# A change to a kernel

A Trainium2 kernel in Tile for eight cores. Each change is traced through the code before it is run; then its result is given, and at the end why.

## The inputs

From the reference program:

~~~python
kernel_name = 'mk_macaron_d1_jaxref_r8_f65872'
~~~

The reference program's inputs, by name, type and shape, before any split over the cores:

~~~text
L0_attn_x: bfloat16 [16, 256, 128]
L0_attn_context: bfloat16 [2, 256, 96]
L0_attn_Wq: bfloat16 [128, 1024]
L0_attn_Wk: bfloat16 [96, 1024]
L0_attn_Wv: bfloat16 [96, 1024]
L0_attn_Wout: bfloat16 [1024, 128]
L0_attn_bout: bfloat16 [128]
L0_ffn_gate_w: bfloat16 [8, 128]
L0_ffn_gate_b: bfloat16 [8]
L0_ffn_expert_bias: bfloat16 [8]
L0_ffn_w1: bfloat16 [8, 128, 512]
L0_ffn_b1: bfloat16 [8, 512]
L0_ffn_w2: bfloat16 [8, 512, 128]
L0_ffn_b2: bfloat16 [8, 128]
~~~

## The kernel

This version passes the check below.

~~~python
from contextlib import ExitStack
from itertools import islice
from concourse import mybir
import concourse.masks as masks
F32 = mybir.dt.float32
BF16 = mybir.dt.bfloat16
I32 = mybir.dt.int32
ALU = mybir.AluOpType
ACT = mybir.ActivationFunctionType
AX = mybir.AxisListType
P = 128
D = 128
NCH = 4
NE = 8
NFF = 4
H = 8
NK = 4
C = 96
LOGIT_SCALE = 1.5 * (128 ** -0.5)
GROUPS = [(0, 1), (2, 3)]
VST = 130
SAFE = (64.0 / 1.5) ** 2
CAP = 96
FLAG = 2
F16 = mybir.dt.float16
GV = 512 + NK * VST
CORES = ("core_a", "core_b", "hbm")
def input_shard_spec():
    return {
        "L0_attn_x": (CORES, None, None),
        "L0_attn_Wq": (None, CORES),
        "L0_attn_Wk": (None, CORES),
        "L0_attn_Wv": (None, CORES),
        "L0_attn_Wout": (CORES, None),
    }
def kernel(tc, ins, outs):
    nc = tc.nc
    g = lambda k: ins[k][tuple(slice(None) for _ in ins[k].shape)]
    out = outs[0]
    with ExitStack() as st:
        cp = st.enter_context(tc.sbuf_pool(name="const", bufs=1))
        wk = st.enter_context(tc.sbuf_pool(name="work", bufs=2))
        ps = st.enter_context(tc.psum_pool(name="ps", bufs=1))
        def big(shape, dt=F32):
            return ps.tile(shape, dt, name="big", tag="big", bufs=4)
        def yt(shape, dt=F32):
            return ps.tile(shape, dt, name="yt", tag="yt", bufs=2)
        def sm(shape, dt=F32):
            return ps.tile(shape, dt, name="sm", tag="sm", bufs=2)
        x_sb = cp.tile([P, NCH, D], BF16, name="x_sb")
        xv = g("L0_attn_x").flatten_outer_dims().rearrange("(p c) d -> p c d", c=NCH)
        nc.sync.dma_start(out=x_sb[:], in_=xv)
        w1s = cp.tile([P, NE, 512], BF16, name="w1s")
        w1 = cp.tile([P, NE, 512], BF16, name="w1")
        w2 = cp.tile([P, NE, NFF, D], BF16, name="w2")
        def load_w1(e, n):
            if e >= 4:
                v = g("L0_ffn_w1")[e:e + n].rearrange("e d f -> d e f")
                nc.sync.dma_start(out=w1s[1:, e:e + n, :], in_=v[1:])
                return
            nc.sync.dma_start(out=w1s[:, e:e + n, :], in_=g("L0_ffn_w1")[e:e + n].rearrange("e d f -> d e f"))
        def load_w0(e, n):
            v = g("L0_ffn_w1")[e:e + n].rearrange("e d f -> d e f")
            nc.sync.dma_start(out=w0r[1:, e - 4:e - 4 + n, :], in_=v[0:1].broadcast_to([P - 1, n, 512]))
        def load_w2(e, n):
            nc.sync.dma_start(out=w2[:, e:e + n], in_=g("L0_ffn_w2")[e:e + n].rearrange("e (p j) d -> p e j d", j=NFF))
        zer = cp.tile([P, P], BF16, name="zer")
        nc.vector.memset(zer[:], 0.0)
        gw = cp.tile([NE, D], BF16, name="gw")
        nc.scalar.dma_start(out=gw[:], in_=g("L0_ffn_gate_w"))
        gb = cp.tile([P, 2, NE], BF16, name="gb")
        ctx_n = cp.tile([P, NK, C], BF16, name="ctx_n")
        idb = cp.tile([P, P], BF16, name="idb")
        masks.make_identity(nc, idb[:])
        b1z = cp.tile([P, 512], BF16, name="b1z")
        nc.vector.memset(b1z[:], 0.0)
        nc.scalar.dma_start(out=b1z[0:NE, :], in_=g("L0_ffn_b1"))
        wv = cp.tile([C, D], BF16, name="wv")
        wo = cp.tile([P, D], BF16, name="wo")
        wkk = cp.tile([C, D], BF16, name="wkk")
        wq = cp.tile([P, D], BF16, name="wq")
        b1r = cp.tile([P, 512], BF16, name="b1r")
        w0r = cp.tile([P, 4, 512], BF16, name="w0r")
        nc.gpsimd.memset(b1r[:].bitcast(F32), 0.0)
        load_w1(0, 2)
        nc.sync.dma_start(out=ctx_n[:], in_=g("L0_attn_context").flatten_outer_dims().rearrange("(p k) c -> p k c", k=NK))
        nc.sync.dma_start(out=wq[:], in_=g("L0_attn_Wq"))
        nc.sync.dma_start(out=wkk[:], in_=g("L0_attn_Wk"))
        nc.sync.dma_start(out=wv[:], in_=g("L0_attn_Wv"))
        load_w1(2, 2)
        nc.sync.dma_start(out=wo[:], in_=g("L0_attn_Wout"))
        nc.sync.dma_start(out=b1r[0:1, :], in_=g("L0_ffn_b1")[3:4, :])
        load_w2(0, 2)
        load_w1(4, 2)
        load_w0(4, 2)
        nc.gpsimd.dma_start(out=gb[:, 0, :], in_=g("L0_ffn_gate_b")[None, :].broadcast_to([P, NE]))
        nc.gpsimd.dma_start(out=gb[:, 1, :], in_=g("L0_ffn_expert_bias")[None, :].broadcast_to([P, NE]))
        tri = cp.tile([P, P], BF16, name="tri")
        ecb = cp.tile([P, NE], BF16, name="ecb")
        iot = cp.tile([P, NE * CAP], F16, name="iot")
        jcol = cp.tile([P, NE], F32, name="jcol")
        idh = cp.tile([P, P], F16, name="idh")
        oneh = cp.tile([P, P], F16, name="oneh")
        frac = cp.tile([CAP, CAP], BF16, name="frac")
        nc.gpsimd.iota(iot[:], pattern=[[1, NE * CAP]], base=0, channel_multiplier=0, allow_small_or_imprecise_dtypes=True)
        masks.make_upper_triangular(nc, tri[:], val=1.0, diag=False)
        nc.gpsimd.iota(jcol[:], pattern=[[CAP, NE]], base=0, channel_multiplier=0, allow_small_or_imprecise_dtypes=True)
        nc.gpsimd.tensor_scalar(ecb[:], jcol[:], 1.0 / P, None, ALU.mult)
        b2 = cp.tile([NE, D], BF16, name="b2")
        b2r = cp.tile([CAP, NE, D], BF16, name="b2r")
        bo = cp.tile([P, D], BF16, name="bo")
        ones = cp.tile([P, P], BF16, name="ones")
        nc.vector.memset(ones[:], 1.0)
        eps = cp.tile([P, 1], F32, name="eps")
        nc.vector.memset(eps[:], 1e-5)
        pre = cp.tile([P, 4], BF16, name="pre")
        nc.scalar.activation(pre[:], ones[:, 0:4], ACT.Sqrt)
        mhalf = cp.tile([P, NCH], F32, name="mhalf")
        nc.vector.memset(mhalf[:], -0.5)
        gv = cp.tile([P, GV], BF16, name="gv")
        rank = cp.tile([P, NCH, NE], F32, name="rank")
        def more_consts():
            nc.gpsimd.tensor_copy(idh[:], idb[:])
            nc.gpsimd.memset(oneh[:], 1.0)
            nc.gpsimd.memset(frac[:], 0.0)
            nc.gpsimd.memset(frac[:64], 1.0 / 64)
            nc.gpsimd.iota(jcol[:], pattern=[[CAP, NE]], base=0, channel_multiplier=1, allow_small_or_imprecise_dtypes=True)
            nc.gpsimd.memset(gv[:, 512:].rearrange("p (k v) -> p k v", v=VST)[:, :, 128:130], 1.0)
        cmax = cp.tile([P, 4], F32, name="cmax")
        csum = cp.tile([P, 4], F32, name="csum")
        lg1 = cp.tile([P, NCH, NE], F32, name="lg1")
        amat = cp.tile([P, P], BF16, name="amat")
        ez = cp.tile([P, 4, P], BF16, name="ez")
        nc.vector.memset(ez[:], 0.0)
        gb32 = cp.tile([P, NE], F32, name="gb32")
        gwT = cp.tile([P, NE], BF16, name="gwT")
        sgw = cp.tile([P, NE], F32, name="sgw")
        every = cp.tile([P, 8, GV], BF16, name="every")
        def fold_mm(e):
            f_p = big([P, 512])
            nc.tensor.matmul(f_p[:], amat[:], w1s[:, e, :], start=True, stop=e >= 3)
            if e < 3:
                nc.tensor.matmul(f_p[:], ez[:, e, :], b1z[:], start=False, stop=True)
            return f_p
        def fold_w1(e, f_p=None):
            if e >= 4:
                nc.vector.tensor_tensor(w1[:, e, :], w1s[:, e, :], w0r[:, e - 4, :], ALU.subtract)
                return
            f_p = f_p or fold_mm(e)
            if e < 2:
                nc.scalar.copy(w1[:, e, :], f_p[:])
            elif e == 2:
                nc.vector.tensor_copy(w1[:, e, :], f_p[:])
            else:
                nc.vector.tensor_tensor(w1[:, e, :], f_p[:], b1r[:], ALU.add)
        micro = []
        def tick():
            if micro and next(micro[0], micro) is micro:
                micro.clear()
        class Phase:
            stats = None
            parts = None
        def norm_stats(S, mv, rs):
            n, cs, x = S.n, S.cs, S.x
            stats = S.stats
            if stats is None:
                stats = wk.tile([P, n, 6], F32, name="stats")
                for i, c in enumerate(cs):
                    nc.vector.bn_stats(stats[:, i, :], x[:, c, :])
            for i, c in enumerate(cs):
                nc.vector.bn_aggr(mv[:, i, :], stats[:, i, :])
            S.mv, S.rs = mv, rs
            ve = wk.tile([P, n], F32, name="ve")
            if S is SA or S is SB:
                nc.scalar.activation(ve[:], mv[:, :, 1], ACT.Sqrt, bias=eps[:])
                return ve
            nc.vector.tensor_scalar(ve[:], mv[:, :, 1], 1e-5, None, ALU.add)
            nc.gpsimd.tensor_tensor(rs, ve[:], mhalf[:, 0:n], ALU.pow)
        def norm_rows(S, one=False, eng=nc.vector):
            n, cs, x, mv, rs = S.n, S.cs, S.x, S.mv, S.rs
            f = 1 if one else 0
            if S.hi is None:
                S.hi = wk.tile([P, n, D], BF16, name="hi")
                if one:
                    nc.gpsimd.memset(S.hi[:, :, 0:1], 1.0)
            for i, c in enumerate(cs):
                eng.tensor_scalar(S.hi[:, i, f:], x[:, c, f:], mv[:, i, 0:1], rs[:, i:i + 1], ALU.subtract, ALU.mult)
        def act_rows(S, nmr):
            for i, c in enumerate(S.cs):
                nc.scalar.activation(S.hi[:, i, 1:], S.x[:, c, 1:], ACT.Identity, bias=nmr[:, i:i + 1], scale=S.rs[:, i:i + 1])
        def norm_T(S):
            n = S.n
            t_p = sm([P, n * P], BF16)
            for i in range(n):
                nc.tensor.transpose(t_p[:, i * P:(i + 1) * P], S.hi[:, i, :], idb[:])
            S.t_p = t_p
        def norm_hiT(S):
            S.hiT = wk.tile([P, S.n * P], BF16, name="hiT")
            nc.vector.tensor_copy(S.hiT[:], S.t_p[:])
        def norm_steps(S, one=False, eng=nc.vector):
            S.hi = None
            mv = wk.tile([P, S.n, 2], F32, name="mv")
            rs = wk.tile([P, S.n], F32, name="rs")
            norm_stats(S, mv, rs[:])
            yield
            norm_rows(S, one=one, eng=eng)
            yield
            norm_T(S)
            norm_hiT(S)
            yield
        def split_x(S, eng):
            x = S.x[:, S.cs[0]:S.cs[-1] + 1, :]
            S.parts = wk.tile([P, 2, S.n, D], BF16, name="parts")
            eng.tensor_copy(S.parts[:, 0], x)
            eng.tensor_tensor(S.parts[:, 1], x, S.parts[:, 0], ALU.subtract)
        def gate_steps(S, low):
            n, cs, x = S.n, S.cs, S.x
            a = slice(cs[0], cs[-1] + 1)
            sh = [P, n, NE]
            T = lambda name, shape=sh, dt=F32: wk.tile(shape, dt, name=f"{name}{n}")
            if low and S.parts is None:
                split_x(S, nc.vector)
            m = 1 + low
            xT = T("xT", [P, m * n * P], BF16)
            for k in range(m):
                t_p = sm([P, n * P], BF16)
                for i, c in enumerate(cs):
                    r = S.parts[:, k, i, :] if low else x[:, c, :]
                    nc.tensor.transpose(t_p[:, i * P:(i + 1) * P], r, idb[:])
                h = slice(k * n * P, (k + 1) * n * P)
                if S is TA or k == 1:
                    nc.vector.tensor_copy(xT[:, h], t_p[:])
                else:
                    nc.scalar.copy(xT[:, h], t_p[:])
                yield
            lg_p = sm(sh)
            for i in range(n):
                for k in range(i, m * n, n):
                    nc.tensor.matmul(lg_p[:, i, :], xT[:, k * P:(k + 1) * P], gwT[:], start=k == i, stop=k + n >= m * n)
            yield
            mv, rs = S.mv, S.rs
            ms = T("ms") if low else S.ms
            if low:
                nc.vector.tensor_tensor(ms[:], sgw[:, None, :].broadcast_to(sh), mv[:, :, 0:1].broadcast_to(sh), ALU.mult)
            l0 = T("l0")
            nc.vector.tensor_tensor(l0[:], lg_p[:], ms[:], ALU.subtract)
            yield
            if low:
                S.lg = T("lg")[:]
            else:
                S.lg = lg1[:, a, :]
            for i in range(n):
                nc.vector.scalar_tensor_tensor(S.lg[:, i, :], l0[:, i, :], rs[:, i:i + 1], gb32[:], ALU.mult, ALU.add)
            yield
            mx = T("mx", [P, n])
            nc.vector.tensor_reduce(mx[:], S.lg, op=ALU.max, axis=AX.X)
            yield
            S.oh = T("oh", sh, BF16)
            nc.vector.tensor_tensor(S.oh[:], S.lg, mx[:, :, None].broadcast_to(sh), ALU.is_ge)
            yield
        def route_steps(S, r):
            n, oh = S.n, S.oh
            sh = [P, n, NE]
            T = lambda name, shape=sh, dt=F32: wk.tile(shape, dt, name=f"{name}{n}")
            pos = sm(sh)
            nc.tensor.matmul(pos[:], ones[:], ecb[:, None, :].broadcast_to(sh), start=True, stop=False)
            nc.tensor.matmul(pos[:, 1::2, :], ones[:], oh[:, 0::2, :], start=False, stop=False)
            nc.tensor.matmul(pos[:], tri[:], oh[:], start=False, stop=True)
            ct = (yt if S is SA or S is SB else sm)([P, n // 2, NE])
            nc.tensor.matmul(ct[:], ones[:], oh[:, 0::2, :], start=True, stop=False)
            nc.tensor.matmul(ct[:], ones[:], oh[:, 1::2, :], start=False, stop=True)
            yield
            p1 = T("p1")
            nc.vector.tensor_tensor(p1[:], pos[:], oh[:], ALU.mult)
            yield
            sl = T("sl", [P, n])
            nc.vector.tensor_reduce(sl[:], p1[:], op=ALU.add, axis=AX.X)
            dg = T("dg", [P, n, P], F16)
            for i in range(n):
                nc.gpsimd.tensor_scalar(dg[:, i, :], idh[:], sl[:, i:i + 1], None, ALU.mult)
            yield
            S.pd = T("pd", [P, n, NE * CAP], BF16)
            for i in range(n):
                nc.vector.tensor_scalar(S.pd[:, i, :], iot[:], sl[:, i:i + 1], None, ALU.is_equal)
                yield
            nc.vector.tensor_reduce(cmax[:, r:r + 1], ct[:], op=ALU.max, axis=AX.XY)
            nc.vector.tensor_reduce(csum[:, r:r + 1], ct[:], op=ALU.add, axis=AX.XY)
            yield
            sr_p = sm([P, n * P])
            nc.tensor.matmul(sr_p[:], oneh[:], dg[:].rearrange("p n t -> p (n t)"), start=True, stop=True)
            sr = T("sr", [P, n * P], F16)
            nc.scalar.copy(sr[:], sr_p[:])
            yield
            S.pc = T("pc", [P, NE, n * P], BF16)
            for e in range(NE):
                nc.vector.tensor_scalar(S.pc[:, e, :], sr[:], jcol[:, e:e + 1], None, ALU.is_equal)
                yield
        class Sparse:
            def __init__(self, R, i0, S, acc, dst, pe_b2=False, last=yt):
                self.bank = last
                self.R, self.i0, self.S, self.acc, self.dst = R, i0, S, acc, dst
                self.pe_b2, self.then = pe_b2, None
                self.xg, self.hs, self.ys, self.c_p = {}, {}, {}, {}
            def disp(self, q):
                xg_p = big([P, 4, CAP])
                for i in range(2):
                    nc.tensor.matmul(xg_p[:].rearrange("p e s -> p (e s)"), self.S.hi[:, i, :], self.R.pd[:, self.i0 + i, q * 4 * CAP:(q + 1) * 4 * CAP], start=i == 0, stop=i == 1)
                xg = self.xg[q] = wk.tile([P, 4, CAP], BF16, name="xg", bufs=4)
                nc.scalar.copy(xg[:], xg_p[:])
            def head(self, e):
                hs = self.hs[e] = wk.tile([P, NFF, CAP], BF16, name="hs", bufs=4)
                h_p = big([P, NFF, CAP])
                for j in range(NFF):
                    nc.tensor.matmul(h_p[:, j, :], w1[:, e, :].rearrange("d (p j) -> d j p", j=NFF)[:, j, :], self.xg[e // 4][:, e % 4, :], start=True, stop=True)
                nc.scalar.activation(hs[:], h_p[:], ACT.Relu)
            def tail(self, e):
                q, k = divmod(e, 2)
                last = q == 3
                if k == 0 or last:
                    self.y_p = (self.bank if last else yt)([P, 2 - last, D])
                y = self.y_p[:CAP, k * (not last), :]
                hs = self.hs.pop(e)
                for j in range(NFF):
                    nc.tensor.matmul(y, hs[:, j, :], w2[:, e, j, :], start=j == 0, stop=j == NFF - 1 and not self.pe_b2)
                if self.pe_b2:
                    nc.tensor.matmul(y, frac[:], b2r[:, e, :], start=False, stop=True)
                if last:
                    if k == 0:
                        self.ys[q] = wk.tile([P, 2, D], BF16, name="ys", bufs=8)
                    o = self.ys[q][:CAP, k, :]
                    if self.pe_b2:
                        nc.scalar.copy(o, y)
                    else:
                        nc.vector.tensor_tensor(o, y, b2r[:CAP, e, :], ALU.add)
                elif k == 1:
                    ys = self.ys[q] = wk.tile([P, 2, D], BF16, name="ys", bufs=8)
                    if self.pe_b2:
                        nc.scalar.copy(ys[:CAP], self.y_p[:CAP])
                        return
                    nc.vector.tensor_tensor(ys[:CAP], self.y_p[:CAP], b2r[:CAP, q * 2:(q + 1) * 2, :], ALU.add)
            def comb_part(self, i, e0, e1):
                if e0 == 0:
                    self.c_p[i] = big([P, D])
                t = self.i0 + i
                for e in range(e0, e1):
                    nc.tensor.matmul(self.c_p[i][:], self.R.pc[:CAP, e, t * P:(t + 1) * P], self.ys[e // 2][:CAP, e % 2, :], start=e == 0, stop=e == NE - 1)
                if e1 == NE:
                    self.comb_out(i)
            def comb(self, i):
                self.comb_part(i, 0, NE)
            def comb_both(self):
                for e0, e1 in ((0, 6), (6, NE)):
                    for i in range(2):
                        self.comb_part(i, e0, e1)
            def comb_out(self, i):
                c_p = self.c_p.pop(i)
                c = self.S.cs[i]
                nc.vector.scalar_tensor_tensor(self.dst(i), c_p[:], 0.5, self.S.x[:, c, :], ALU.mult, ALU.add)
                A = self.then
                if A is not None:
                    if i == 0:
                        A.stats = wk.tile([P, A.n, 6], F32, name="stats")
                    nc.vector.bn_stats(A.stats[:, i, :], self.dst(i))
        def ffn_setup(x, cs):
            S = Phase()
            S.x, S.cs, S.n = x, cs, len(cs)
            return S
        def onehot_T(S):
            N = S.n * P
            ot_p = sm([NE, N], BF16)
            for i in range(S.n):
                nc.tensor.transpose(ot_p[:, i * P:(i + 1) * P], S.ohb[:, i, :], idb[:])
            S.ohT = wk.tile([NE, N], BF16, name="ohT")
            nc.scalar.copy(S.ohT[:], ot_p[:])
        def add_b2(S, acc, first):
            b_p = sm([P, S.n, D])
            for i in range(S.n):
                nc.tensor.matmul(b_p[:, i, :], S.ohT[:, i * P:(i + 1) * P], b2[:], start=True, stop=True)
            if len(first) == S.n:
                a = slice(S.cs[0], S.cs[-1] + 1)
                nc.vector.tensor_tensor(acc[:, a, :], acc[:, a, :], b_p[:], ALU.add)
                return
            for i, c in enumerate(S.cs):
                src = acc if i in first else S.x
                nc.vector.tensor_tensor(acc[:, c, :], src[:, c, :], b_p[:, i, :], ALU.add)
        def ffn_main(S, acc, idx, dst=None, first=False, bias=(3, 5)):
            n = len(idx)
            N = n * P
            per = 512 // N
            tok = slice(idx[0] * P, (idx[-1] + 1) * P)
            def head(e):
                hs = wk.tile([P, NFF, N], BF16, name=f"hs{n}", bufs=3 if n > 1 else 4)
                for jj in range(0, NFF, per):
                    h_p = big([P, per, N])
                    for j in range(jj, jj + per):
                        nc.tensor.matmul(h_p[:, j - jj, :], w1[:, e, :].rearrange("d (p j) -> d j p", j=NFF)[:, j, :], S.hiT[:, tok], start=True, stop=True)
                    nc.scalar.activation(hs[:, jj:jj + per, :], h_p[:], ACT.Relu)
                return hs
            def tail(e, hs):
                y_p = yt([P, n, D])
                for i in range(n):
                    for j in range(NFF):
                        nc.tensor.matmul(y_p[:, i, :], hs[:, j, i * P:(i + 1) * P], w2[:, e, j, :], start=(j == 0), stop=(j == NFF - 1))
                for i, k in enumerate(idx):
                    c = S.cs[k]
                    src = S.x if first and e == 0 else acc
                    to = dst[:, i * D:(i + 1) * D] if (dst is not None and e == NE - 1) else acc[:, c, :]
                    nc.vector.scalar_tensor_tensor(to, y_p[:, i, :], S.ohh[:, k, e:e + 1], src[:, c, :], ALU.mult, ALU.add)
                if first and e == bias[0]:
                    onehot_T(S)
                if first and e == bias[1]:
                    add_b2(S, acc, idx)
            return head, tail
        def attn_phase(x, cs, acc):
            S = Phase()
            S.x, S.cs, S.n, S.acc = x, cs, len(cs), acc
            n, N = S.n, S.n * P
            def pro():
                a = slice(cs[0], cs[-1] + 1)
                yield from norm_steps(S, eng=nc.vector if cs[0] == 0 else nc.gpsimd)
                nc.gpsimd.tensor_tensor(acc[:, a, :], x[:, a, :], bo[:, None, :].broadcast_to([P, n, D]), ALU.add)
                yield
            def head(h):
                ex = wk.tile([P, NK, N], BF16, name="ex", bufs=3)
                for kk in range(0, NK, 2):
                    s_p = big([P, 2, N])
                    for k in (kk, kk + 1):
                        nc.tensor.matmul(s_p[:, k - kk, :], every[:, h, k * P:(k + 1) * P], S.hiT[:], start=True, stop=True)
                    nc.scalar.activation(ex[:, kk:kk + 2, :], s_p[:], ACT.Exp, scale=LOGIT_SCALE)
                return ex
            def tail(h, ex):
                o_p = yt([P, n, 256])
                for i in range(n):
                    for k in range(NK):
                        nc.tensor.matmul(o_p[:, i, 0:129], ex[:, k, i * P:(i + 1) * P], every[:, h, 512 + k * VST:512 + k * VST + 129], start=(k == 0), stop=(k == NK - 1))
                yield
                tick()
                rc = wk.tile([P, n, 1], F32, name="rc")
                nc.vector.reciprocal(rc[:], o_p[:, :, 128:129])
                tick()
                for i, c in enumerate(cs):
                    nc.vector.scalar_tensor_tensor(acc[:, c, :], o_p[:, i, 0:128], rc[:, i, :], acc[:, c, :], ALU.mult, ALU.add)
                    tick()
            return pro(), (head, tail), S
        safe = cp.tile([P, 1], F32, name="safe")
        ctxT = cp.tile([C, NK * P], BF16, name="ctxT")
        wT = cp.tile([P, P + 2 * C], BF16, name="wT")
        qv = cp.tile([C, 2, P], BF16, name="qv")
        sq = cp.tile([P, 512], BF16, name="sq")
        def prep():
            t_p = sm([C, NK, P], BF16)
            for k in range(NK):
                nc.tensor.transpose(t_p[:, k, :], ctx_n[:, k, :], idb[:])
            nc.scalar.copy(ctxT[:], t_p[:].rearrange("c k p -> c (k p)"))
            yield
            t_p = big([P, P + 2 * C], BF16)
            nc.tensor.transpose(t_p[:, 0:P], wq[:], idb[:])
            nc.tensor.transpose(t_p[:, P:P + C], wkk[:], idb[:C, :C])
            nc.tensor.transpose(t_p[:, P + C:], wv[:], idb[:C, :C])
            yield
            nc.vector.tensor_copy(wT[:], t_p[:])
            yield
            m_p = sm([C, 2, P])
            nc.tensor.matmul(m_p[:, 0, :], wT[:, P:P + C], wT[:, 0:P], start=True, stop=True)
            nc.tensor.matmul(m_p[:, 1, :], wT[:, P + C:], wo[:], start=True, stop=True)
            nc.vector.tensor_copy(qv[:], m_p[:])
            yield
            gg_p = big([P, 512])
            nc.tensor.matmul(gg_p[:], qv[:, 0, :], ctxT[:], start=True, stop=True)
            nc.scalar.copy(gv[:, 0:512], gg_p[:])
            vo_p = big([P, NK, D])
            for k in range(NK):
                nc.tensor.matmul(vo_p[:, k, :], ctxT[:, k * P:(k + 1) * P], qv[:, 1, :], start=True, stop=True)
            nc.scalar.copy(gv[:, 512:].rearrange("p (k v) -> p k v", v=VST)[:, :, 0:128], vo_p[:])
            yield
            with tc.collective(replica_groups=[list(range(8))], shared_outs=[every[:]], sems=1) as cc:
                (recv,) = cc.sems
                cc.remote_dma_broadcast_einops(every[:], gv[:], remote_sem=recv, repeat="R p f -> S p R f")
                yield
                cc.wait_inc(recv, 16, acquire=[every[:]])
            yield
            nc.gpsimd.tensor_tensor(sq[:], gv[:, 0:512], gv[:, 0:512], ALU.mult)
            yield
            n_p = big([P, 512])
            nc.tensor.matmul(n_p[:], ones[:], sq[:], start=True, stop=True)
            nm = cp.tile([P, 1], F32, name="nm")
            nc.vector.tensor_reduce(nm[:], n_p[:], op=ALU.max, axis=AX.X)
            nc.vector.tensor_scalar(safe[:], nm[:], SAFE, None, ALU.is_le)
            yield
        NG = len(GROUPS)
        x1 = [cp.tile([P, NCH, D], F32, name=f"x1_{i}") for i in range(NG)]
        x2 = [cp.tile([P, NCH, D], F32, name=f"x2_{i}") for i in range(NG)]
        x3 = [cp.tile([P, NCH, D], F32, name=f"x3_{i}") for i in range(NG)]
        mine = [cp.tile([P, 2 * D + FLAG * (i == 0)], BF16, name=f"mine_{i}") for i in range(NG)]
        fulls = [cp.tile([P, 8, 2 * D + FLAG * (i == 0)], BF16, name=f"full_{i}") for i in range(NG)]
        PARTS = [(0, slice(0, P))] + [(1, slice(q, q + P // 4)) for q in range(0, P, P // 4)]
        SA, SB = (ffn_setup(x_sb, cs) for cs in GROUPS)
        TA, TB = (ffn_setup(x2[i], cs) for i, cs in enumerate(GROUPS))
        attn = [attn_phase(x1[i], cs, x2[i]) for i, cs in enumerate(GROUPS)]
        def out_rows(c):
            return mine[c // 2][:, c % 2 * D:(c % 2 + 1) * D]
        F1 = [Sparse(S, 0, S, x1[i], lambda j, i=i: x1[i][:, 2 * i + j, :]) for i, S in enumerate((SA, SB))]
        F2 = [Sparse(S, 0, S, x3[i], lambda j, i=i: out_rows(2 * i + j), i == 0, (yt, sm)[i]) for i, S in enumerate((TA, TB))]
        F1[0].then = attn[0][2]
        def sparse_pro(S, r):
            S.hi = None
            mv = wk.tile([P, S.n, 2], F32, name="mv")
            rs = wk.tile([P, S.n], F32, name="rs")
            gate = gate_steps(S, True)
            split_x(S, nc.gpsimd)
            norm_stats(S, mv, rs[:])
            norm_rows(S, one=True, eng=nc.gpsimd)
            yield
            yield from gate
            yield from route_steps(S, r)
        def advance(gen, k=1):
            for _ in range(k):
                if next(gen, StopIteration) is StopIteration:
                    return
        def exhaust(gen):
            for _ in gen:
                pass
        def chain(*gs):
            for x in gs:
                yield from x
        E = mybir.EngineType
        wup = yt([P, P])
        def warm(k):
            for _ in range(k):
                nc.tensor.matmul(wup[:], zer[:], zer[:], start=True, stop=True)
        pr = prep()
        mv4 = cp.tile([P, NCH, 2], F32, name="mv4")
        rs4 = cp.tile([P, NCH], F32, name="rs4")
        for i, S in enumerate((SA, SB)):
            S.mv, S.rs = mv4[:, 2 * i:2 * i + 2, :], rs4[:, 2 * i:2 * i + 2]
        for S in (SA, SB):
            S.hi = wk.tile([P, S.n, D], BF16, name="hi")
            nc.vector.memset(S.hi[:, :, 0:1], 1.0)
        def late_loads():
            nc.gpsimd.memset(w0r[0:1].bitcast(F32), 0.0)
            load_w2(2, 2)
            load_w1(6, 2)
            nc.sync.dma_start(out=b2r[:], in_=g("L0_ffn_b2")[None, :, :].broadcast_to([CAP, NE, D]))
            load_w0(6, 2)
            load_w2(4, 2)
            load_w2(6, 2)
            nc.sync.dma_start(out=b2[:], in_=g("L0_ffn_b2"))
            nc.sync.dma_start(out=bo[:], in_=g("L0_attn_bout")[None, :].broadcast_to([P, D]))
        nmr = cp.tile([P, NCH], F32, name="nmr")
        route = [route_steps(S, i) for i, S in enumerate((SA, SB))]
        def top1(S, gate, consts):
            j = S.cs[0]
            ve = norm_stats(S, S.mv, S.rs)
            yield
            consts()
            S.ms = wk.tile([P, 2, NE], F32, name="ms2")
            nc.vector.tensor_tensor(S.ms[:], sgw[:, None, :].broadcast_to([P, 2, NE]), S.mv[:, :, 0:1].broadcast_to([P, 2, NE]), ALU.mult)
            next(gate)
            yield
            nc.vector.reciprocal(S.rs, ve[:])
            yield
            nm = nmr[:, j:j + 2]
            nc.vector.scalar_tensor_tensor(nm, S.mv[:, :, 0], -1.0, S.rs, ALU.mult, ALU.mult)
            yield
            next(gate)
            yield
            yield from gate
        def start():
            late_loads()
            nc.vector.tensor_copy(amat[:], idb[:])
            nc.vector.tensor_copy(ez[:, :, 0], idb[:, 0:4])
            nc.vector.memset(amat[0:1, :], -1.0)
            nc.vector.memset(amat[0:1, 0:1], 0.0)
            warm(20)
            g_p = yt([P, NE], BF16)
            nc.tensor.transpose(g_p[:], gw[:], idb[:NE, :NE])
            nc.scalar.copy(gwT[:], g_p[:])
            gates = [gate_steps(S, False) for S in (SA, SB)]
            s_p = yt([P, NE])
            def consts_a():
                nc.vector.tensor_copy(sgw[:], s_p[:])
            def consts_b():
                nc.vector.tensor_tensor(gb32[:], gb[:, 0, :], gb[:, 1, :], ALU.add)
            ta, tb = (top1(S, gate, f) for S, gate, f in zip((SA, SB), gates, (consts_a, consts_b)))
            next(gates[0])
            next(ta)
            next(gates[1])
            nc.tensor.matmul(s_p[:], ones[:], gwT[:], start=True, stop=True)
            next(tb)
            nc.gpsimd.dma_start(out=w1s[0:1, 4:, :], in_=g("L0_ffn_b1")[None, 4:NE, :])
            warm(2)
            next(ta)
            warm(4)
            advance(ta, 3)
            act_rows(SA, nmr[:, 0:2])
            next(tb)
            fold_w1(0)
            next(ta)
            next(tb)
            next(ta)
            next(tb)
            next(ta)
            next(tb)
            norm_rows(SB, one=True, eng=nc.gpsimd)
            more_consts()
            nc.gpsimd.iota(rank[:], pattern=[[0, NCH], [-1, NE]], base=NE, channel_multiplier=0, allow_small_or_imprecise_dtypes=True)
            ra, rb = route
            next(ra)
            next(tb)
            next(ra)
            next(tb)
            next(ra)
            next(tb)
            next(pr)
            fold_w1(1)
            next(pr)
            advance(ra, 2)
            F1[0].disp(0)
            F1[0].disp(1)
            next(pr)
            next(pr)
            fold_w1(2)
            next(rb)
            advance(rb, 2)
        fills = {}
        def at(u, gen, k=1):
            fills.setdefault(u, []).append((gen, k))
        def once(f, *a):
            f(*a)
            yield
        pending = []
        def run(u):
            for gen, k in fills.get(u, ()):
                advance(gen, k)
        pending = []
        def drain():
            t, a = pending.pop(0)
            exhaust(t(*a) or ())
        def flush():
            while pending:
                drain()
        def unit(name, lag, head, tail, k):
            r = head(k)
            pending.append((tail, (k,) if r is None else (k, r)))
            rest = None
            while len(pending) > lag:
                t, a = pending[0]
                rest = t(*a) if r is not None else None
                if rest is None:
                    break
                pending.pop(0)
                next(rest)
            run(f"{name}{k}m")
            if rest is not None:
                exhaust(rest)
            while len(pending) > lag:
                t, a = pending.pop(0)
                t(*a)
            while micro:
                tick()
            run(f"{name}{k}")
        def ffn_units(F, name, lag=2):
            for e in range(NE):
                unit(name, lag, F.head, F.tail, e)
        def attn_units(m, name):
            for h in range(H):
                unit(name, 1, *m, h)
        pros = [a[0] for a in attn]
        rt = [sparse_pro(S, 2 + i) for i, S in enumerate((TA, TB))]
        for u, e in ((0, 3), (1, 4), (2, 5), (3, 6), (4, 7)):
            at(f"F1A{u}", once(fold_w1, e))
        at("F1A0", route[0])
        at("F1A0", pr)
        at("F1A1", route[1], 3)
        at("F1A2", pr)
        ra, rb = route
        at("F1A3", ra, 4)
        at("F1A5", ra, 5)
        at("F1A6", rb, 1)
        for e in (0, 1, 3, 4):
            at(f"F1B{e}", rb, 2)
        for e in (0, 1):
            at(f"F1A{6 + e}", once(F1[1].disp, e))
        at("F1B2m", once(nc.scalar.activation, pre[:], ones[:, 0:4], ACT.Exp))
        for c in (0, 1):
            at("F1B2m", once(F1[0].comb, c))
        at("F1B2m", pros[0])
        at("F1B2m", pr)
        at("F1B5m", pros[0])
        at("F1B7", pros[0])
        at("F1B.", pros[0], 9)
        at("F1B.", pr)
        for c in (0, 1):
            at(f"AA{c}", once(F1[1].comb, c))
        for u in (2, 3, 6, 6):
            at(f"AA{u}", pros[1])
        at("AA4", pr, 9)
        def short(gen, k):
            micro.append(islice(gen, k))
            yield
        def weave(*gens):
            gens = list(gens)
            while gens:
                for x in list(gens):
                    if next(x, gens) is gens:
                        gens.remove(x)
            yield
        a, b = rt
        at("AB0", a)
        at("AB2m", a, 2)
        at("AB3m", a)
        at("AB3m", short(a, 4))
        at("AB5m", a)
        at("AB5m", short(a, 4))
        at("AB6m", a)
        for q in (0, 1):
            at("AB7m", once(F2[0].disp, q))
        at("AB7m", a)
        at("AB.", b)
        at("F2A2", a, 4)
        at("F2A4", b)
        at("F2A5m", b)
        at("F2A5m", a, 2)
        at("F2A6m", b, 5)
        for _ in range(2):
            at("F2A7", once(drain))
        at("F2A7", b, 5)
        at("F2A7", a, 2)
        for c in (0, 1):
            at("F2A.", once(F2[0].comb_part, c, 0, 6))
            at("F2A.", once(F2[1].disp, c))
        at("F2A.", b, 2)
        for c in (0, 1):
            at("F2A.", once(F2[0].comb_part, c, 6, NE))
        def flag():
            m = cp.tile([P, 1], F32, name="cmx")
            nc.vector.tensor_reduce(m[:], cmax[:], op=ALU.max, axis=AX.X)
            t = cp.tile([P, 1], F32, name="ctot")
            nc.vector.tensor_reduce(t[:], csum[:], op=ALU.add, axis=AX.X)
            nc.vector.tensor_scalar(t[:], t[:], 4.0 * 256, safe[:], ALU.is_equal, ALU.mult)
            nc.vector.tensor_scalar(mine[0][:, 2 * D:], m[:].broadcast_to([P, FLAG]), CAP + 0.5, t[:], ALU.is_le, ALU.mult)
            yield
        at("F2A.", flag())
        at("F2A.", b, 4)
        for u in (1, 2, 3, 4):
            at(f"F2B{u}", b)
        with tc.manual_schedule(engines={E.PE, E.DVE, E.Activation, E.Pool}):
            start()
            ffn_units(F1[0], "F1A")
            ffn_units(F1[1], "F1B")
            flush()
            run("F1B.")
            attn_units(attn[0][1], "AA")
            attn_units(attn[1][1], "AB")
            flush()
            run("AB.")
            ffn_units(F2[0], "F2A", 3)
            flush()
            run("F2A.")
            ffn_units(F2[1], "F2B", 3)
            flush()
            F2[1].comb_both()
        ov = out[:, :, :].flatten_outer_dims().rearrange("(r p c) d -> p r c d", r=8, p=P)
        def send():
            with tc.collective(replica_groups=[list(range(8))], shared_outs=[f[:] for f in fulls], sems=len(PARTS)) as cc:
                for sem, (i, ps_) in zip(cc.sems, PARTS):
                    cc.remote_dma_broadcast_einops(fulls[i][ps_], mine[i][ps_], remote_sem=sem, repeat="R p f -> S p R f")
                for sem, (i, ps_) in zip(cc.sems, PARTS):
                    cc.wait_inc(sem, 16, acquire=[fulls[i][ps_]])
            for j, (i, ps_) in enumerate(PARTS):
                (nc.sync if j % 2 == 0 else nc.scalar).dma_start(out=ov[ps_, :, 2 * i:2 * i + 2, :], in_=fulls[i][ps_, :, 0:2 * D].rearrange("p r (c d) -> p r c d", d=D))
        send()
        def attention_with_max(x, cs, acc):
            S = Phase()
            S.x, S.cs, S.n = x, cs, len(cs)
            for _ in norm_steps(S):
                pass
            a = slice(cs[0], cs[-1] + 1)
            nc.gpsimd.tensor_tensor(acc[:, a, :], x[:, a, :], bo[:, None, :].broadcast_to([P, S.n, D]), ALU.add)
            for h in range(H):
                for i, c in enumerate(cs):
                    s_p = big([P, 512])
                    nc.tensor.matmul(s_p[:], S.hiT[:, i * P:(i + 1) * P], every[:, h, 0:512], start=True, stop=True)
                    mx = wk.tile([P, 1], F32, name="amx")
                    nc.vector.tensor_reduce(mx[:], s_p[:], op=ALU.max, axis=AX.X)
                    nb = wk.tile([P, 1], F32, name="anb")
                    nc.vector.tensor_scalar(nb[:], mx[:], -LOGIT_SCALE, None, ALU.mult)
                    ex = wk.tile([P, 512], BF16, name="aex")
                    sums = wk.tile([P, 1], F32, name="asum")
                    nc.scalar.activation(ex[:], s_p[:], ACT.Exp, bias=nb[:], scale=LOGIT_SCALE, accum_out=sums[:])
                    t_p = sm([P, NK, P], BF16)
                    for k in range(NK):
                        nc.tensor.transpose(t_p[:, k, :], ex[:, k * P:(k + 1) * P], idb[:])
                    eT = wk.tile([P, NK, P], BF16, name="aeT")
                    nc.vector.tensor_copy(eT[:], t_p[:])
                    o_p = yt([P, D])
                    for k in range(NK):
                        nc.tensor.matmul(o_p[:], eT[:, k, :], every[:, h, 512 + k * VST:512 + k * VST + 128], start=(k == 0), stop=(k == NK - 1))
                    rc = wk.tile([P, 1], F32, name="arc")
                    nc.vector.reciprocal(rc[:], sums[:])
                    nc.vector.scalar_tensor_tensor(acc[:, c, :], o_p[:], rc[:], acc[:, c, :], ALU.mult, ALU.add)
        def gate_rows(S, lg):
            n = S.n
            T = lambda name, shape, dt=F32: wk.tile(shape, dt, name=f"{name}f")
            mx, wm = T("mx", [P, n]), T("wm", [P, n])
            nc.vector.tensor_reduce(mx[:], lg, op=ALU.max, axis=AX.X)
            wr = T("wr", [P, n, NE])
            for i in range(n):
                nc.vector.scalar_tensor_tensor(wr[:, i, :], lg[:, i, :], mx[:, i:i + 1], rank[:, i, :], ALU.is_ge, ALU.mult)
            nc.vector.tensor_reduce(wm[:], wr[:], op=ALU.max, axis=AX.X)
            S.ohh, S.ohb = T("ohh", [P, n, NE]), T("ohb", [P, n, NE], BF16)
            for i in range(n):
                nc.vector.tensor_scalar(S.ohh[:, i, :], wr[:, i, :], wm[:, i:i + 1], 0.5, ALU.is_equal, ALU.mult)
            nc.vector.tensor_copy(S.ohb[:], S.ohh[:])
        okm = cp.tile([P, 1], F32, name="okm")
        nc.vector.tensor_reduce(okm[:], fulls[0][:, :, 2 * D], op=ALU.min, axis=AX.X)
        okv = cp.tile([P, 1], I32, name="okv")
        nc.vector.tensor_copy(okv[:], okm[:])
        ok = nc.values_load(okv[0:1, 0:1], min_val=0, max_val=1, skip_runtime_bounds_check_because="the result of comparisons")
        with tc.If(ok == 0, preferred_fallthrough_block=False):
            for i, cs in enumerate(GROUPS):
                S = (SA, SB)[i]
                S.hi = None
                norm_rows(S, one=True)
                norm_T(S)
                norm_hiT(S)
                gate_rows(S, lg1[:, cs[0]:cs[-1] + 1, :])
                head, tail = ffn_main(S, x1[i], (0, 1), first=True)
                for e in range(NE):
                    tail(e, head(e))
                attention_with_max(x1[i], cs, x2[i])
                S = ffn_setup(x2[i], cs)
                for _ in norm_steps(S, one=True):
                    pass
                for _ in gate_steps(S, True):
                    pass
                gate_rows(S, S.lg)
                head, tail = ffn_main(S, x3[i], (0, 1), dst=mine[i], first=True)
                for e in range(NE):
                    tail(e, head(e))
            send()
~~~

## The check

Each version is built for the chip and then run in the instruction-level simulator with its race detector on. The run must end, and the outputs must be finite and agree with the reference within bounds. A version can fail by a data race, a semaphore race, a deadlock, NaN or inf, wrong values, a read of memory that it has not written, or a refusal by the build. The simulator fills memory that was never written with NaN and refuses most reads of bytes that still belong to an earlier tile. Tile gives a tile its slot at its first write; tiles of one tag take their slots in the order in which the code first writes them, while other ready work may be reordered; a deadlock over slots is found when the kernel is built.

## Change 1, to the kernel above

~~~diff
--- before.py
+++ after.py
@@ -68,7 +68,11 @@
         nc.vector.memset(zer[:], 0.0)
         gw = cp.tile([NE, D], BF16, name="gw")
         nc.scalar.dma_start(out=gw[:], in_=g("L0_ffn_gate_w"))
+        pre = cp.tile([P, 4], BF16, name="pre")
+        nc.scalar.activation(pre[:], zer[:, 0:4], ACT.Sqrt)
         gb = cp.tile([P, 2, NE], BF16, name="gb")
+        nc.gpsimd.dma_start(out=gb[:, 0, :], in_=g("L0_ffn_gate_b")[None, :].broadcast_to([P, NE]))
+        nc.gpsimd.dma_start(out=gb[:, 1, :], in_=g("L0_ffn_expert_bias")[None, :].broadcast_to([P, NE]))
         ctx_n = cp.tile([P, NK, C], BF16, name="ctx_n")
         idb = cp.tile([P, P], BF16, name="idb")
         masks.make_identity(nc, idb[:])
@@ -93,8 +97,6 @@
         load_w2(0, 2)
         load_w1(4, 2)
         load_w0(4, 2)
-        nc.gpsimd.dma_start(out=gb[:, 0, :], in_=g("L0_ffn_gate_b")[None, :].broadcast_to([P, NE]))
-        nc.gpsimd.dma_start(out=gb[:, 1, :], in_=g("L0_ffn_expert_bias")[None, :].broadcast_to([P, NE]))
         tri = cp.tile([P, P], BF16, name="tri")
         ecb = cp.tile([P, NE], BF16, name="ecb")
         iot = cp.tile([P, NE * CAP], F16, name="iot")
@@ -113,8 +115,6 @@
         nc.vector.memset(ones[:], 1.0)
         eps = cp.tile([P, 1], F32, name="eps")
         nc.vector.memset(eps[:], 1e-5)
-        pre = cp.tile([P, 4], BF16, name="pre")
-        nc.scalar.activation(pre[:], ones[:, 0:4], ACT.Sqrt)
         mhalf = cp.tile([P, NCH], F32, name="mhalf")
         nc.vector.memset(mhalf[:], -0.5)
         gv = cp.tile([P, GV], BF16, name="gv")
@@ -160,6 +160,10 @@
         class Phase:
             stats = None
             parts = None
+        def bn(S, i):
+            if i == 0:
+                S.stats = wk.tile([P, S.n, 6], F32, name="stats")
+            nc.vector.bn_stats(S.stats[:, i, :], S.x[:, S.cs[i], :])
         def norm_stats(S, mv, rs):
             n, cs, x = S.n, S.cs, S.x
             stats = S.stats
@@ -358,9 +362,7 @@
                 nc.vector.scalar_tensor_tensor(self.dst(i), c_p[:], 0.5, self.S.x[:, c, :], ALU.mult, ALU.add)
                 A = self.then
                 if A is not None:
-                    if i == 0:
-                        A.stats = wk.tile([P, A.n, 6], F32, name="stats")
-                    nc.vector.bn_stats(A.stats[:, i, :], self.dst(i))
+                    bn(A, i)
         def ffn_setup(x, cs):
             S = Phase()
             S.x, S.cs, S.n = x, cs, len(cs)
@@ -581,36 +583,35 @@
                 nc.vector.tensor_copy(sgw[:], s_p[:])
             def consts_b():
                 nc.vector.tensor_tensor(gb32[:], gb[:, 0, :], gb[:, 1, :], ALU.add)
-            ta, tb = (top1(S, gate, f) for S, gate, f in zip((SA, SB), gates, (consts_a, consts_b)))
+            ta, tb = (top1(S, gate, f) for S, gate, f in zip((SA, SB), gates, (consts_a, lambda: None)))
             next(gates[0])
             next(ta)
             next(gates[1])
             nc.tensor.matmul(s_p[:], ones[:], gwT[:], start=True, stop=True)
-            next(tb)
             nc.gpsimd.dma_start(out=w1s[0:1, 4:, :], in_=g("L0_ffn_b1")[None, 4:NE, :])
             warm(2)
             next(ta)
             warm(4)
+            next(ta)
+            consts_b()
             advance(ta, 3)
             act_rows(SA, nmr[:, 0:2])
-            next(tb)
             fold_w1(0)
+            bn(SB, 0)
             next(ta)
-            next(tb)
+            bn(SB, 1)
             next(ta)
-            next(tb)
-            next(ta)
-            next(tb)
-            norm_rows(SB, one=True, eng=nc.gpsimd)
             more_consts()
             nc.gpsimd.iota(rank[:], pattern=[[0, NCH], [-1, NE]], base=NE, channel_multiplier=0, allow_small_or_imprecise_dtypes=True)
             ra, rb = route
+            next(tb)
             next(ra)
             next(tb)
             next(ra)
             next(tb)
             next(ra)
             next(tb)
+            norm_rows(SB, one=True, eng=nc.gpsimd)
             next(pr)
             fold_w1(1)
             next(pr)
@@ -620,6 +621,7 @@
             next(pr)
             next(pr)
             fold_w1(2)
+            exhaust(tb)
             next(rb)
             advance(rb, 2)
         fills = {}
~~~

### Trace

1. Hunks, in order.
 - Constants: `pre` and its `Sqrt` move up and read `zer[:, 0:4]` instead of `ones[:, 0:4]`; the two `gb` loads on the gpsimd queue move above `make_identity`. The old sites are deleted.
 - New helper `bn(S, i)`: a `stats` tile in `wk` (2 slots) plus one `bn_stats`.
 - `comb_out`: its inline statistics become `bn(A, i)`.
 - `start`: `tb` gets `lambda: None`, and `consts_b()` is called directly. The trips of `ta` and `tb` are regrouped, with `bn(SB, 0)` and `bn(SB, 1)` between them. `norm_rows(SB)` moves after the first three trips of `ra`. `exhaust(tb)` comes before `next(rb)`. Touched: tag `sm` (2 slots), `yt`, `mv4`, `rs4`, `lg1`, `gb32`.

2. The moved `pre`. `nc.vector.memset(zer[:], 0.0)` stands two statements above, so the ACT read has a writer under that name, and Tile orders the two engines. The operand is a [P,4] bf16 SBUF slice, as before, and sqrt of 0 is finite. The only later use of `pre` is the `Exp` at "F1B2m", which overwrites it. Closed.

3. The moved `gb` loads. Is the tile declared before them? `gb = cp.tile([P, 2, NE], BF16, name="gb")` is the line directly above. They fill `gb[:, 0, :]` and `gb[:, 1, :]`, which `consts_b` reads later. `cp` tiles have fixed slots, and the space is unchanged.

4. Does `bn(A, i)` read the same data as the old line? `A` is `attn[0][2]`, with `S.x = x1[0]`, `cs = (0, 1)`, `n = 2`. The old operand was `self.dst(i)` = `x1[0][:, 0 + i, :]`; the new one is `S.x[:, S.cs[i], :]` = `x1[0][:, i, :]`. Identical. The tile is made at i = 0 in both, and combs run with c = 0 and then 1. The instance attribute masks `stats = None`, which `norm_stats` tests.

5. `ta` by hand. `top1` trips: #1 `norm_stats`; #2 consts, `ms`, gate to `lg_p`; #3 reciprocal; #4 `nm`; #5 gate to `l0`; #6 `S.lg`; #7 `mx`; #8 `oh`. The new code makes #1, #2, #3, then `consts_b()`, then #4 to #6, `act_rows`, `fold_w1(0)`, `bn(SB, 0)`, #7, `bn(SB, 1)`, #8. Trip #6 reads `gb32`; is it written by then? `consts_b()` stands before `advance(ta, 3)`, so yes. `act_rows(SA, nmr[:, 0:2])` follows #4, which writes `nmr` columns 0 and 1. Trip #2 reads `sgw` through `consts_a`, and `s_p` is written by the matmul before it. `SA.oh` exists after #8, ahead of the first `next(ra)`.

6. `tb` by hand. `bn(SB, 0)` and `bn(SB, 1)` fill both rows of `SB.stats` from `x_sb` chunks 2 and 3. Trip #1 finds `S.stats` set, skips `bn_stats`, aggregates into `mv4[:, 2:4]`, and issues the ACT Sqrt because `S is SB`. Then `ra` #1, `tb` #2, `ra` #2, `tb` #3, `ra` #3, `tb` #4. `norm_rows(SB)` reads `rs4[:, 2:4]`, written at #3, and `mv4`, written at #1; column 0 of `SB.hi` was memset earlier. `exhaust(tb)` runs #5 to #8, setting `SB.oh` just before `next(rb)` reads `oh`. `exhaust` is defined above `start`. The stale `SB.stats` has no later reader: the fallback calls only `norm_rows` on SB. So no unwritten byte is read here.

7. Tag `sm`, the delicate place. First writes in order: SA `t_p`, SB `t_p`, SA `lg_p` (`ta` #2), `pos` of `ra` #1, SB `lg_p` (`tb` #2), prep's `t_p` (`pr` #1), prep's `m_p` (`pr` #4), `pos` of `rb`. SB `lg_p` now stays live until `l0` inside `exhaust(tb)`, after `m_p`. Does `m_p` need the slot of `lg_p`? With strict rotation it would: slots 0,1,0,1,0,1,0, so `m_p` would wait for `lg_p`, while DVE's `nc.vector.tensor_copy(qv[:], m_p[:])` stands ahead of `l0`, a cycle.

8. Is the allotment rotating? The kernel before the change answers this with tag `yt`, also 2 slots. `wup` is first written by `warm(20)`, then `g_p`, then `s_p`, and only after `s_p` does the code run `warm(2)` and `warm(4)` on `wup`. Rotation would give `s_p` the slot of `wup`, with `wup`'s last PE accesses behind the matmul into `s_p`: a deadlock in a kernel that passes. So any free slot is taken; `s_p` took `g_p`'s.
 Applied here: prep's `t_p` takes the slot of `pos`, freed by `p1` at `ra` #2. It is freed itself by the `ctxT` copy in `pr` #1, and `m_p` takes that slot. At most two are live: `lg_p` and one other. `rb`'s `pos` then finds `lg_p` (after `l0`) or `m_p` (after `qv`) released. No cycle.

9. In-order queues between engines. PE: `pos`, `ct`, SB `lg_p`, prep transposes, fold 1, weight transposes, dispatch, `m_p`, fold 2, `rb`'s `pos`. DVE: `oh` of SA, aggregation of SB, `p1`, `ms`, `sl`, reciprocal, `nm`, `pd`, `wT`, `qv`, fold 2 copy, `l0` to `oh` of SB. (`ms` at `tb` #2 in fact precedes `p1`; either way it needs only `sgw` and `mv4`.) Every DVE wait on PE targets something PE reaches using earlier DVE work. ACT's Sqrt for SB waits on the aggregation, which waits only on earlier DVE work. Pool: `more_consts`, `rank`, `dg` of `ra` #3 after `sl`, then `norm_rows(SB)`. `idh` is copied before `dg`. No loop.

10. Other tags. `ve2`-like short tiles (`ve`, `ms2`, `xT2`, `l02`, `mx2`, `oh2`, `stats`) have 2 slots and one use each for SA and SB in this stretch, so nothing is overwritten. `yt`: `ct` of `ra` and of `rb` stay live into F1A as before, since `ra` enters it after five trips and `rb` after three, unchanged; `pr` still has four trips. `big` keeps its order: fold 0, fold 1, weight transposes, two `xg_p`, fold 2. Later fills see the same generator states.

11. Arithmetic is the same throughout: the same statistics, the same bias sum, the same gate. PSUM accesses pass through Tile's bank tracking, and no semaphore is hand-written here. The riskiest new access is SB `lg_p` held across prep's `sm` tiles; the `ctxT` copy frees the second slot for `m_p`, and `exhaust(tb)` reads `lg_p` before `rb` needs `oh`. The forecast is that the version passes.

Verdict before the run: it passes the check (chance of passing: 90 in 100).

### Result

The version passed the check.

## Why change 1 passed

A near version read memory that it had not written, or went out of bounds:

~~~text
concourse.bass_interp.WorkerFailure: Worker process crashed during simulation: 1 (exit code 1), 2 (exit code 1), 3 (exit code 1), 4 (exit code 1), 5 (exit code 1), 6 (exit code 1), 7 (exit code 1), 8 (exit code 1)
Worker 1 raised RuntimeError: Attempt to read data for sbuf tensor idh_148 (id: 27) accessed memory that's uninitialized
(The other workers' errors are in this exception's `raised`, and on stderr.)
~~~

From that version to this one:

~~~diff
--- before.py
+++ after.py
@@ -602,4 +602,6 @@
             bn(SB, 1)
             next(ta)
+            more_consts()
+            nc.gpsimd.iota(rank[:], pattern=[[0, NCH], [-1, NE]], base=NE, channel_multiplier=0, allow_small_or_imprecise_dtypes=True)
             ra, rb = route
             next(tb)
@@ -611,6 +613,4 @@
             next(tb)
             norm_rows(SB, one=True, eng=nc.gpsimd)
-            more_consts()
-            nc.gpsimd.iota(rank[:], pattern=[[0, NCH], [-1, NE]], base=NE, channel_multiplier=0, allow_small_or_imprecise_dtypes=True)
             next(pr)
             fold_w1(1)
~~~

The place most likely to break is the Pool-written constants that `route_steps` reads. The third trip of `ra` runs `nc.gpsimd.tensor_scalar(dg[:, i, :], idh[:], sl[:, i:i + 1], None, ALU.mult)`, and the only writer of `idh` is `nc.gpsimd.tensor_copy(idh[:], idb[:])` inside `more_consts()`. The regrouping moves `norm_rows(SB, one=True, eng=nc.gpsimd)` behind the first three trips of `ra`. In this version `more_consts()` and the `rank` iota stay in front of `ra, rb = route`, so `idh` is written before `dg`.

The near version differs only there: both lines follow `norm_rows(SB)`, after the third `next(ra)`. Dependencies are taken from the order in which the code issues accesses, so the read of `idh` had no earlier write to wait for. The message names that tensor: "sbuf tensor idh_148 ... accessed memory that's uninitialized". That rule comes from the code and the message.

The other regroupings hold as well. `consts_b()` writes `gb32` before the sixth trip of `ta` reads it, both `bn(SB, ...)` calls precede the first trip of `tb`, and `exhaust(tb)` sets `SB.oh` before `next(rb)`.

On a chip. No chip run of this version is shown, and a pass in the simulator leaves that open.

The trace in hindsight. The forecast was right. Step 9 touches the decisive order in "`idh` is copied before `dg`", but only in a list about queue cycles; step 11 calls SB's `lg_p` the riskiest access instead. Three details of the trace are wrong, none of them decisive. Step 2 counts two statements between the `zer` memset and its use, but the memset stands four statements above the `Sqrt`. Step 9 lists `sl` before the reciprocal of SB, but `tb` #3 precedes `ra` #3, so the reciprocal comes first; `sl` needs only `p1`, so no cycle follows. Step 6 says that the fallback calls only `norm_rows` on SB, but it also calls `norm_T`, `norm_hiT`, `gate_rows` and `ffn_main`, none of which reads `SB.stats`. Step 6's "no unwritten byte is read here" holds, though its list omits `idh`. Step 10's four `pr` trips and five and three `ra` and `rb` trips recount correctly. Step 8's free-slot rule is inferred from `wup`, `g_p` and `s_p`; the pass supports no deadlock over `sm`, without proving the rule.

To carry over. When generator trips are regrouped around a helper that writes constants, list which trip first reads each constant and check that the helper's call still stands before that trip.
